# A change to a kernel

A Trainium2 kernel in raw Bass. Each change is traced through the code before it is run; then its result is given, and at the end why.

## The inputs

From the reference program:

~~~python
kernel_name = 'mk_flamingo_gated_d1_seqx_r4_973ce6'
~~~

The reference program's inputs, by name, type and shape:

~~~text
x: float32 [32, 256, 256]
ctx_1024: float32 [32, 256, 256]
g_xattn: float32 [1]
g_ffn: float32 [1]
L0_xattn_Wq: float32 [256, 256]
L0_xattn_bq: float32 [256]
L0_xattn_Wk: float32 [256, 256]
L0_xattn_bk: float32 [256]
L0_xattn_Wv: float32 [256, 256]
L0_xattn_bv: float32 [256]
L0_xattn_Wo: float32 [256, 256]
L0_xattn_bo: float32 [256]
L0_ffn_kernel: bfloat16 [256, 256]
L0_ffn_input_scale: float32 [1]
L0_ffn_kernel_scale: float32 [1]
L0_ffn_bias: bfloat16 [256]
~~~

## The kernel

This version passes the check below. Parts that the changes do not touch are left out, as marked.

~~~python
from contextlib import ExitStack
import concourse.bass as bass
from concourse import mybir
ALU = mybir.AluOpType
ACT = mybir.ActivationFunctionType
AX = mybir.AxisListType
BF16 = mybir.dt.bfloat16
F32 = mybir.dt.float32
I32 = mybir.dt.int32
P = 128
NB = 32
TOK = 256
E = 256
D = 16
NJ = E // D
EC = E // P
TT = TOK // P
TOPK = 64
GH = 8
GT = 2 * GH
RING = 4
OPS = 3
MASKS = 4
PARTS = 3
SPLITS = 96
EPS = 1e-5
BIG = 3.0e38
DROP = 2.0 ** 100
Q_LEVELS = (0, 0, 1, 1, 0, 2)
K_LEVELS = (0, 1, 0, 1, 2, 0)
ROUNDS = TOPK // 8
GUIDES = 4
ACT_TILES = 15
AIM = 60.5
WINDOW = 8
START = 0.25
SLOPE = 0.0040 / 2
NO_POINT = 1000.0
QUARTER = GT // GUIDES
MASK_LAG, MIX_LAG = 2, 4
def at(count):
    return max(count, 0) if isinstance(count, int) else count
def head_of(g, n):
    return 4 * (n % 4) + 2 * g + n // 4
def earlier(b, p, u, g, n, lag, before):
    if n >= lag:
        return b, p, u, g, n - lag
    if before:
        return (b, p, u, 0, n + GH - lag) if g else (b - 1, 1 - p, (u - 1) % OPS, 1, n + GH - lag)
    return None
def build(nc, x, ctx_in, g_x, g_f, Wq, bq, Wk, bk, Wv, bv, Wo, bo, fk, s_in, s_k, fb, out):
    with ExitStack() as stack:
        def sb(name, shape, dt=F32):
            return stack.enter_context(nc.sbuf_tensor(name, shape, dt))
        def ps(name, shape, dt=F32):
            return stack.enter_context(nc.psum_tensor(name, shape, dt))
        def sem(name):
            return stack.enter_context(nc.semaphore(name))
# ... lines 59 to 69 left out
        v_aug = [sb(f"v_aug{p}", [P, 2 * NJ, 2 * D]) for p in range(2)]
        score_sb = sb("score_sb", [P, RING, GT, TOK])
        mx = sb("mx", [P, RING, GT])
        top = sb("top", [P, 2 * GT])
        topT = sb("topT", [P, 2 * GT])
        top_rest = sb("top_rest", [P, 2 * GT])
        parts = sb("parts", [P, PARTS, 2 * GT], BF16)
        thr = sb("thr", [P, RING, GT])
        max8 = sb("max8", [P, 8])
        X = [sb(f"X{k}", [P, 2, GT]) for k in range(2)]
        A = [sb(f"A{k}", [P, 2, GT]) for k in range(2)]
        B = [sb(f"B{k}", [P, 2, GT]) for k in range(2)]
        AB = sb("AB", [P, 2, GT])
# ... lines 83 to 96 left out
        masked = sb("masked", [P, QUARTER, TOK])
        work = masked[:, 0:2, :]
        final_count = sb("final_count", [P, GT])
        following = sb("following", [P, GT, 1 + WINDOW])
# ... lines 101 to 115 left out
        bv_row = sb("bv_row", [1, E])
        unfit = sb("unfit", [P, MASKS, 2, TOK], BF16)
        pT_sb = sb("pT_sb", [P, 2, 2 * TOK])
        o_sb = sb("o_sb", [P, NJ, 4 * D])
# ... lines 120 to 133 left out
        fbias_sb = masked[:, 2, :].bitcast(BF16).rearrange("p (t e) -> p t e", e=E)
        w_raw = score_sb[:, RING - 1, 0:EC, :]
        wT = [sb(f"wT{k}", [P, EC, E]) for k in range(4)]
        b_col = sb("b_col", [P, 3, EC])
# ... lines 138 to 158 left out
        ps_e = ps("ps_e", [P, 2, 512])
# ... lines 160 to 205 left out
        s_copied = sem("scores_copied")
        s_step = sem("selection_steps")
        s_sel = sem("selected")
        s_P = sem("masks_ready")
        s_T = sem("exponents_in_psum")
        s_PT = sem("probs_ready")
        s_top = sem("maxima_gathered")
# ... lines 213 to 239 left out
        def carry(eng):
            eng.sem_inc(s_carrier, 1)
# ... lines 242 to 244 left out
        QK_MOVES = len(Q_LEVELS) * 16
        O_MOVES = (EC + 1) * 16
        V_MOVES = NJ * 16
        M_MOVES = 4 * PARTS * 16
        q_scr = nc.dram_tensor("q_scr", (3, E, TOK), BF16).ap()
        k_scr = nc.dram_tensor("k_scr", (3, E, TOK), BF16).ap()
        v_scr = nc.dram_tensor("v_scr", (TOK, E), F32).ap()
        o_scr = nc.dram_tensor("o_scr", (2 * D, NJ, TOK), F32).ap()
        r_scr = nc.dram_tensor("r_scr", (NJ, TOK), F32).ap()
        CONSTANTS = 36 + OPS
        def one_run(ap):
            return ap.rearrange("j (a k) -> (j a) k", k=NJ * TOK // P)
        def one(ap, b):
            return ap[bass.ds(b, 1)].rearrange("b p t e -> p (b t) e")
        def schedule(eng, batch):
            for b in range(4):
                batch(b, b % 2, b % OPS, lambda d, b=b: 0 <= b + d < NB)
            with eng.Fori(4, NB - 4, 2 * OPS) as start:
                i = nc.s_assert_within(start, 4, NB - 4 - 2 * OPS,
                                       skip_runtime_bounds_check_because="the loop's last start is one stride below its end")
                for k in range(2 * OPS):
                    batch(i + k, k % 2, (4 + k) % OPS, lambda d: True)
            for b in range(NB - 4, NB):
                batch(b, b % 2, b % OPS, lambda d, b=b: 0 <= b + d < NB)
        block = stack.enter_context(nc.Block())
        @block.sync
        def _(sp):
            def load_front(b):
                sp.wait_ge(s_xn[0], at(b))
                carry(sp)
                sp.dma_start(x_in[:], one(x_dram, b)).then_inc(s_x, 16)
                sp.wait_ge(s_ft, at(b))
                carry(sp)
                sp.dma_start(ctx_sb[:], one(ctx_dram, b)).then_inc(s_ctx, 16)
            def move_operands(b):
                for k, (scr, levels, stored, moved) in enumerate(((q_scr, Q_LEVELS, s_qd, s_qm),
# ... lines 281 to 287 left out
                    if k == 0:
                        sp.wait_ge(s_kh, at(b))
                    else:
                        sp.wait_ge(s_qh, b + 1)
                    carry(sp)
# ... lines 293 to 296 left out
            def move_values(b, p):
# ... lines 298 to 305 left out
                carry(sp)
                with nc.allow_non_contiguous_dma(reason="one key row of a head is 64 bytes"):
                    by_block = v_scr.rearrange("(h t) (j d) -> j t h d", t=D, d=D)
                    for j in range(NJ):
# ... lines 310 to 312 left out
            def move_maxima(b, u):
                sp.wait_ge(s_pk, 5 * b + 5)
                carry(sp)
                sp.wait_ge(s_T, at(16 * (b - OPS + 1)))
                carry(sp)
                for k in range(PARTS):
                    row = qs[u][SPLITS + k:SPLITS + k + 1].rearrange("o h (a c j) t -> o c (h a) (j t)", a=2, c=4)
                    for c in range(4):
                        sp.dma_start(row[:, c], parts[32 * c:32 * c + 32, k, :]).then_inc(s_mr, 16)
# ... lines 322 to 351 left out
            def store(b, p):
                sp.wait_ge(s_res, b + 1)
                carry(sp)
                sp.dma_start(one(out_dram, b), x_res[p][:]).then_inc(s_out, 16)
                sp.wait_ge(s_out, 16 * (b + 1))
                carry(sp)
# ... lines 358 to 392 left out
        def _(pool):
# ... lines 394 to 398 left out
            nc.gpsimd.tensor_copy(identb[:], ident[:]).then_inc(s_id, 1)
            nc.gpsimd.tensor_scalar(dropb[:], ident[:], -DROP, None, ALU.mult).then_inc(s_id, 1)
            for u in range(OPS):
                pool.wait_ge(s_id, 4 + u)
# ... lines 403 to 428 left out
            def layernorm(b, k, src, dst):
                pool.wait_ge(s_mv[k], b + 1)
                carry(pool)
                nc.gpsimd.tensor_scalar(var[k][:], mv[k][:, :, 1], EPS, None, ALU.add).then_inc(s_ln[k], 1)
                pool.wait_ge(s_ln[k], 4 * b + 1)
                nc.gpsimd.tensor_tensor(rstd[k][:], var[k][:], half_c[:], ALU.pow).then_inc(s_ln[k], 1)
# ... lines 435 to 437 left out
                carry(pool)
                nc.gpsimd.tensor_scalar(nmr[k][:], nmr[k][:], -1.0, None, ALU.mult).then_inc(s_ln[k], 1)
                pool.wait_ge(s_ln[k], 4 * b + 4)
                carry(pool)
                for t in range(TT):
                    ins = nc.gpsimd.tensor_scalar(dst[:, t, :], src[:, t, :], rstd[k][:, t:t + 1], nmr[k][:, t:t + 1],
                                                  ALU.mult, ALU.add)
                ins.then_inc(s_xn[k], 1)
            def front_layernorm(b):
                pool.wait_ge(s_ft, at(b))
                layernorm(b, 0, x_in, xn_sb)
# ... lines 449 to 470 left out
            def operands_by_head(b, u, k):
                pool.wait_ge((s_qm, s_km)[k], QK_MOVES * (b + 1))
                carry(pool)
                pool.wait_ge(s_T, at(16 * (b - OPS + 1)))
                carry(pool)
                nc.gpsimd.tensor_copy((qs, ks)[k][u][0:SPLITS].rearrange("d h j t -> d j h t"),
                                      rows[:].rearrange("d j (h t) -> d j h t", t=D)).then_inc((s_qh, s_kh)[k], 1)
            def gather_maxima(b, p):
                pool.wait_ge(s_copied, 16 * b + 16)
                carry(pool)
                nc.gpsimd.tensor_copy(top[:].rearrange("p (a g j) -> p g a j", a=4, j=2),
                                      mx[:, 2 * p:2 * p + 2, :].rearrange("p s (c a j) -> p (s c) a j", c=2, j=2)).then_inc(s_top, 1)
# ... lines 483 to 497 left out
            def normalise_attention(b, p):
                pool.wait_ge(s_xr, 16 * (b + 1))
                for t in range(TT):
                    ins = nc.gpsimd.tensor_tensor(x_res[p][:, t, :], x_res[p][:, t, :], bo_row[:], ALU.add)
                ins.then_inc(s_xg, 1)
                pool.wait_ge(s_rb, 16 * EC * (b + 1))
                pool.wait_ge(s_Om, O_MOVES * (b + 1))
                nc.gpsimd.tensor_tensor(attT[:], attT[:], recT[:], ALU.mult).then_inc(s_norm, 1)
            def second_layernorm(b, p):
                pool.wait_ge(s_y, at(b))
                carry(pool)
                layernorm(b, 1, x_res[p], xb_sb)
            def round_tokens(b):
                pool.wait_ge(s_mg, b + 1)
                nc.gpsimd.tensor_tensor(ysum_sb, y_sb[:], magic_sb[:], ALU.add).then_inc(s_add, 1)
                pool.wait_ge(s_add, b + 1)
                pool.wait_ge(s_qt, at(b))
                nc.gpsimd.tensor_tensor(xq_sb[:], ysum_sb, magic_sb[:], ALU.subtract).then_inc(s_q, 1)
# ... lines 516 to 548 left out
        def _(pe):
# ... lines 550 to 559 left out
            def front_transposes(b):
                pe.wait_ge(s_xn[0], b + 1)
                pe.wait_ge(s_ctx, 16 * b + 16)
                pe.wait_ge(s_pv, at(b))
                pe.wait_ge(s_pe, at(2 * b))
                for dst, src in ((ps_a, xn_sb), (ps_b, ctx_sb)):
                    for c in range(EC):
                        for t in range(TT):
                            ins = nc.tensor.transpose(dst[:, c * TOK + t * P:c * TOK + t * P + P],
                                                      src[:, t, c * P:c * P + P], ident[:])
                ins.then_inc(s_ft, 1)
            def project(b, k):
                if k == 0:
                    pe.wait_ge(s_fe, 2 * b + 2)
                dst, src = ((ps_a, xT), (ps_b, cT))[k]
                for oc in range(EC):
                    for ic in range(EC):
                        ins = nc.tensor.matmul(dst[:, oc * TOK:(oc + 1) * TOK], wT[k][:, ic, oc * P:oc * P + P],
                                               src[:, ic, :], start=(ic == 0), stop=(ic == EC - 1))
                ins.then_inc(s_fp, 1)
            def project_values(b):
                pe.wait_ge(s_pe, 2 * b + 1)
                for t in range(TT):
                    for ic in range(EC):
                        nc.tensor.matmul(ps_a[:, t * E:(t + 1) * E], cT[:, ic, t * P:(t + 1) * P], wT[2][:, ic, :],
                                         start=(ic == 0), stop=False)
                    ins = nc.tensor.matmul(ps_a[:, t * E:(t + 1) * E], ones_r[:], bv_row[:], start=False, stop=True)
                ins.then_inc(s_fv, 1)
            def scores(b, u, g, n):
                H = 16 * b + GH * g + n
                h = head_of(g, n)
                if g == 0 and n == 0:
                    pe.wait_ge(s_qh, b + 1)
                    pe.wait_ge(s_kh, b + 1)
                pe.wait_ge(s_copied, at(H - 1))
                for jh in range(2):
                    ins = nc.tensor.matmul(ps_s[:, n % 2, jh * TOK:(jh + 1) * TOK],
                                           qs[u][0:SPLITS, h, 8 * jh:8 * jh + 8, :].rearrange("d j t -> d (j t)"),
                                           ks[u][0:SPLITS, h, :, :].rearrange("d j t -> d (j t)"), start=True, stop=True)
                ins.then_inc(s_S, 1)
            def exponents(b, p, u, g, n):
                H = 16 * b + GH * g + n
                h = head_of(g, n)
                if g == 0 and n == 0:
                    pe.wait_ge(s_mr, M_MOVES * (b + 1))
                pe.wait_ge(s_P, H + 1)
                pe.wait_ge(s_PT, at(H - 1))
                for kc in range(2):
                    nc.tensor.matmul(ps_e[:, n % 2, kc * TOK:(kc + 1) * TOK],
                                     ks[u][:, h, 8 * kc:8 * kc + 8, :].rearrange("d j t -> d (j t)"),
                                     qs[u][:, h, :, :].rearrange("d j t -> d (j t)"), start=True, stop=False)
                    for jh in range(2):
                        ins = nc.tensor.matmul(ps_e[:, n % 2, kc * TOK + jh * P:kc * TOK + jh * P + P],
                                               unfit[:, n % MASKS, jh, kc * P:kc * P + P], dropb[:], start=False, stop=(jh == 1))
                ins.then_inc(s_T, 1)
            def mix(b, p, u, g, n):
                H = 16 * b + GH * g + n
# ... lines 617 to 628 left out
            def out_project(b, sums):
                pe.wait_ge(s_norm, b + 1)
                pe.wait_ge(s_load, 2 * sums)
                pe.wait_ge(s_f, at(b))
                for t in range(TT):
                    for c in range(EC):
                        ins = nc.tensor.matmul(ps_x[:, t * E:(t + 1) * E], attT[:, c, t * P:t * P + P], wT[3][:, c, :],
                                               start=(c == 0), stop=(c == EC - 1))
                ins.then_inc(s_op, 1)
            def ffn_transposes(b, sums):
                pe.wait_ge(s_load, 2 * sums)
                pe.wait_ge(s_x1, b + 1)
                pe.wait_ge(s_q, b + 1)
                for c in range(EC):
                    for t in range(TT):
                        ins = nc.tensor.transpose(ps_xb[:, c * TOK + t * P:c * TOK + t * P + P],
                                                  xq_sb[:, t, c * P:c * P + P], identb[:])
                ins.then_inc(s_qt, 1)
            def ffn_matmul(b):
                pe.wait_ge(s_qe, b + 1)
                pe.wait_ge(s_kq, 1)
                for t in range(TT):
                    for c in range(EC):
                        ins = nc.tensor.matmul(ps_x[:, t * E:(t + 1) * E], xqT[:, c, t * P:t * P + P], kq_sb[:, c, :],
                                               start=(c == 0), stop=(c == EC - 1))
                ins.then_inc(s_fm, 1)
            def sum_unsure(i, updated, fed):
                pe.wait_ge(s_x1, at(updated))
                pe.wait_ge(s_f, at(fed))
                pe.wait_ge(s_flag, i + 1)
                nc.tensor.matmul(ps_x[0:1, 0:GT], ones_c[:], unsure_b[:], start=True, stop=True).then_inc(s_fsum, 1)
# ... lines 660 to 665 left out
            for g in range(2):
                for n in range(GH):
                    scores(0, 0, g, n)
            scores(1, 1, 0, 0)
            def mix_stage(b, p, u, g, n, before):
                h = earlier(b, p, u, g, n, MASK_LAG, before)
                if h:
                    exponents(*h)
                h = earlier(b, p, u, g, n, MIX_LAG, before)
                if h:
                    mix(*h)
            def batch(b, p, u, has):
                for g in range(2):
                    mb, mp, mu, mg = (b - 1, 1 - p, (u - 1) % OPS, 1) if g == 0 else (b, p, u, 0)
                    mixes = g == 1 or has(-1)
                    if mixes:
                        sum_unsure(2 * mb + mg, b - 2, b - 2 if g else b - 3)
                    for n in range(GH):
                        if has(1) and (g, n) != (1, GH - 1):
                            scores(b + 1, (u + 1) % OPS, *divmod(GH * g + n + 1, GH))
                        if has(2) and (g, n) == (1, GH - 1):
                            scores(b + 2, (u + 2) % OPS, 0, 0)
                        if mixes:
                            mix_stage(mb, mp, mu, mg, n, has(-1))
                        if has(1) and (g, n) == (0, 0):
                            project_values(b + 1)
# ... lines 692 to 705 left out
            LAST = (NB - 1) % OPS
            for n in range(GH):
                mix_stage(NB - 1, 1, LAST, 1, n, True)
                if n == 3:
# ... lines 710 to 712 left out
                if n == 7:
                    out_project(NB - 2, 2 * NB)
            for n in range(GH - MASK_LAG, GH):
                exponents(NB - 1, 1, LAST, 1, n)
                mix(NB - 1, 1, LAST, 1, n - MASK_LAG)
            for n in range(GH - MASK_LAG, GH):
                mix(NB - 1, 1, LAST, 1, n)
            for b in (NB - 2, NB - 1):
# ... lines 721 to 725 left out
        def _(act):
            for k in range(4):
                act.wait_ge(s_wps, k + 1)
                nc.scalar.copy(wT[k][:].rearrange("p c e -> p (c e)"), ps_a[:]).then_inc(s_wev, 1)
            act.wait_ge(s_small, 16 * 11)
            nc.scalar.activation(tg[:], gates[:], ACT.Tanh).then_inc(s_tanh, 1)
            def evacuate_front(b):
                act.wait_ge(s_ft, b + 1)
                act.wait_ge(s_fp, at(2 * b))
                act.wait_ge(s_fv, at(b))
                nc.scalar.copy(xT[:].rearrange("p c t -> p (c t)"), ps_a[:]).then_inc(s_fe, 1)
                nc.scalar.copy(cT[:].rearrange("p c t -> p (c t)"), ps_b[:]).then_inc(s_fe, 1)
            def evacuate_projection(b, k):
                act.wait_ge(s_fp, 2 * b + k + 1)
                act.wait_ge(s_sp, at(10 * (b - 1) + 5 + 5 * k))
                src = (ps_a, ps_b)[k]
                for c in range(EC):
                    ins = nc.scalar.activation(proj[k][:, c, :], src[:, c * TOK:(c + 1) * TOK], ACT.Identity,
                                               bias=b_col[:, k, c:c + 1], scale=(D ** -0.5 if k == 0 else 1.0))
                ins.then_inc(s_pe, 1)
            def evacuate_values(b):
                act.wait_ge(s_fv, b + 1)
                act.wait_ge(s_vd, at(16 * b))
                nc.scalar.copy(proj[2][:].rearrange("p t e -> p (t e)"), ps_a[:]).then_inc(s_pv, 1)
            def guide_counts(i, slot, r):
                act.wait_ge(s_cnt, at(GUIDES * i + r))
                act.wait_ge(s_thr, GUIDES * i + r + 1)
                for t in range(ACT_TILES):
                    ins = nc.scalar.activation(act_junk[:, t, :], score_sb[:, slot, t, :], ACT.Sign, scale=-1.0,
                                               bias=X[slot % 2][:, 0, t:t + 1], accum_out=count[slot % 2][:, t:t + 1])
                ins.then_inc(s_cnt, 1)
            def exps(i, n):
                H = GH * i + n
                act.wait_ge(s_T, H + 1)
                act.wait_ge(s_PV, at(H - 1))
                nc.scalar.activation(pT_sb[:, n % 2, :], ps_e[:, n % 2, :], ACT.Exp).then_inc(s_PT, 1)
            def evacuate_mixed(b, g, half):
                if g == 0 and half == 0:
                    act.wait_ge(s_Om, at(O_MOVES * b))
                act.wait_ge(s_PV, 16 * b + 8 * g + 4 * half + 4)
                q = 2 * g + half
                nc.scalar.copy(o_sb[:, :, D * q:D * q + D],
                               ps_o[:, half * TOK:(half + 1) * TOK].rearrange("p (j t) -> p j t", t=D)).then_inc(s_O, 1)
            def evacuate_quantised(b):
                act.wait_ge(s_qt, b + 1)
                act.wait_ge(s_fm, at(b))
                nc.scalar.copy(xqT[:].rearrange("p c t -> p (c t)"), ps_xb).then_inc(s_qe, 1)
            def evacuate_ffn(b):
                act.wait_ge(s_fm, b + 1)
                act.wait_ge(s_fb, at(b))
                nc.scalar.activation(f_sb[:].rearrange("p t e -> p (t e)"), ps_x[:], ACT.Copy, scale=oscl[:]).then_inc(s_f, 1)
            act.wait_ge(s_init, 3)
            act.wait_ge(s_id, CONSTANTS)
            for b in range(2):
                evacuate_front(b)
                evacuate_projection(b, 0)
                evacuate_projection(b, 1)
                if b == 0:
                    evacuate_values(0)
            def mixing(b, p, u, g, n, before):
                if n % 4 == 0 and before:
                    done = earlier(b, p, u, g, n, GH, before)
                    evacuate_mixed(done[0], done[3], n // 4)
                h = earlier(b, p, u, g, n, MIX_LAG, before)
                if h:
                    exps(2 * h[0] + h[3], h[4])
            def batch(b, p, u, has):
                for g in range(2):
                    mb, mp, mu, mg = (b - 1, 1 - p, (u - 1) % OPS, 1) if g == 0 else (b, p, u, 0)
                    mixes = g == 1 or has(-1)
                    guided = g == 0 or has(1)
                    for r in range(GUIDES):
                        if guided:
                            guide_counts(2 * b + g + 1, (2 * p + g + 1) % RING, r)
                        for n in (2 * r, 2 * r + 1):
                            if mixes:
                                mixing(mb, mp, mu, mg, n, has(-1))
                            if has(1) and (g, n) == (0, 2):
                                evacuate_values(b + 1)
                            if has(2) and (g, n) == (0, 4):
                                evacuate_front(b + 2)
                            if has(2) and (g, n) == (0, 6):
                                evacuate_projection(b + 2, 0)
                            if has(2) and (g, n) == (1, 0):
                                evacuate_projection(b + 2, 1)
                            if has(-3) and (g, n) == (0, 5):
                                evacuate_quantised(b - 3)
                            if has(-3) and (g, n) == (0, 7):
                                evacuate_ffn(b - 3)
            for r in range(GUIDES):
                guide_counts(0, 0, r)
            schedule(act, batch)
            LAST = (NB - 1) % OPS
            for n in range(GH):
                mixing(NB - 1, 1, LAST, 1, n, True)
                if n == 5:
                    evacuate_quantised(NB - 3)
                if n == 7:
                    evacuate_ffn(NB - 3)
            evacuate_mixed(NB - 1, 1, 0)
            for n in range(GH - MIX_LAG, GH):
                exps(2 * NB - 1, n)
            evacuate_mixed(NB - 1, 1, 1)
            for b in (NB - 2, NB - 1):
                evacuate_quantised(b)
                evacuate_ffn(b)
        @block.vector
        def _(dve):
            def moments(b, k, src):
                dve.wait_ge(s_xn[k], at(b))
                for t in range(TT):
                    nc.vector.bn_stats(stat6[k][:, t, :], src[:, t, :]).then_inc(s_bn[k], 1)
                dve.wait_ge(s_bn[k], at(TT * b + TT))
                carry(dve)
                for t in range(TT):
                    ins = nc.vector.bn_aggr(mv[k][:, t, :], stat6[k][:, t, :])
                ins.then_inc(s_mv[k], 1)
            def front_moments(b):
                dve.wait_ge(s_x, 16 * (b + 1))
                moments(b, 0, x_in)
            front_moments(0)
            dve.wait_ge(s_small, 16 * 11)
            nc.vector.tensor_scalar(b_col[:, 0, :], b_col[:, 0, :], D ** -0.5, None, ALU.mult).then_inc(s_init, 1)
            nc.vector.tensor_tensor(oscl[:], scl[:, 0:1], scl[:, 1:2], ALU.mult).then_inc(s_init, 1)
            dve.wait_ge(s_tanh, 1)
            nc.vector.tensor_scalar(bo_row[:], bo_row[:], tg[:, 0:1], None, ALU.mult).then_inc(s_init, 1)
            nc.vector.reciprocal(rscl[:], scl[:]).then_inc(s_init, 1)
            dve.wait_ge(s_init, 4)
            def exponent(dst, src):
                return nc.vector.tensor_scalar(dst.bitcast(I32), src.bitcast(I32), 0x7F800000, None, ALU.bitwise_and)
            def magnitude(dst, src):
                return nc.vector.tensor_scalar(dst.bitcast(I32), src.bitcast(I32), 0x7FFFFFFF, None, ALU.bitwise_and)
            def magic(dst):
                return nc.vector.tensor_scalar(dst, dst, 2.0 ** -6, 1.5 * 2.0 ** 20, ALU.max, ALU.mult)
            def link(ins, value):
                ins.then_inc(s_init, 1)
                dve.wait_ge(s_init, at(value))
            link(nc.vector.tensor_scalar(y_sb[:], fk_sb[:], rscl[:, 1:2], None, ALU.mult), 5)
            link(exponent(magic_sb[:], y_sb[:]), 6)
            link(magic(magic_sb[:]), 7)
            link(nc.vector.tensor_tensor(set_sb, y_sb[:], magic_sb[:], ALU.add), 8)
            link(nc.vector.tensor_tensor(y_sb[:], set_sb, magic_sb[:], ALU.subtract), 9)
            link(magnitude(yabs_sb, y_sb[:]), 10)
            link(nc.vector.tensor_scalar(set_sb, yabs_sb, 448.0, 3.0e38, ALU.is_gt, ALU.mult), 11)
            link(nc.vector.tensor_scalar(set_sb, set_sb, 3.0e38, None, ALU.mult), 12)
            link(nc.vector.tensor_tensor(magic_sb[:], set_sb, set_sb, ALU.subtract), 13)
            nc.vector.tensor_tensor(kq_sb[:], y_sb[:], magic_sb[:], ALU.add).then_inc(s_kq, 1)
            dve.wait_ge(s_kq, 1)
            def copy_scores(i, slot, n, jh):
                H = GH * i + n
                if jh == 0:
                    dve.wait_ge(s_S, H + 1)
                t = 2 * n + jh
                ins = nc.vector.tensor_scalar(score_sb[:, slot, t, :], ps_s[:, n % 2, jh * TOK:(jh + 1) * TOK], 0.0, None, ALU.add, ALU.max, accum_out=mx[:, slot, t:t + 1])
                if jh == 1:
                    ins.then_inc(s_copied, 1)
            def start_thresholds(i, slot):
                x = X[slot % 2]
                dve.wait_ge(s_copied, GH * i + GH)
                carry(dve)
                dve.wait_ge(s_thr, at(GUIDES * i))
                carry(dve)
                nc.vector.tensor_scalar(x[:, 0, :], mx[:, slot, :], START, None, ALU.mult).then_inc(s_thr, 1)
                nc.vector.memset(A[slot % 2][:], NO_POINT)
                nc.vector.memset(B[slot % 2][:], -NO_POINT).then_inc(s_t0, 1)
                dve.wait_ge(s_t0, i + 1)
                carry(dve)
            def guide_counts(i, slot, r):
                dve.wait_ge(s_thr, GUIDES * i + r + 1)
                for t in range(ACT_TILES, GT):
                    ins = nc.vector.scalar_tensor_tensor(dve_junk[:, t - ACT_TILES, :], score_sb[:, slot, t, :],
                                                         X[slot % 2][:, 0, t:t + 1], minus_twos[:].to_broadcast([P, TOK]), ALU.is_gt, ALU.mult, accum_out=count[slot % 2][:, t:t + 1])
                ins.then_inc(s_dcnt, 1)
            def update_thresholds(i, slot, r):
# ... lines 900 to 908 left out
                dve.wait_ge(s_upd, 1)
                nc.vector.tensor_scalar(above[:], off, 0.0, None, ALU.is_gt)
                nc.vector.tensor_scalar(below[:], off, 0.0, None, ALU.is_le)
                nc.vector.tensor_tensor(square[:], x[:, 1, :], x[:, 1, :], ALU.mult)
                nc.vector.scalar_tensor_tensor(newton[:], x[:, 1, :], SLOPE, mx[:, slot, :], ALU.mult,
# ... lines 914 to 917 left out
                nc.vector.copy_predicated(hi_side[:], below[:], x[:])
                nc.vector.tensor_tensor(newton[:], newton[:], x[:, 0, :], ALU.add)
                if r:
                    nc.vector.tensor_scalar(far_f[:], square[:], (WINDOW - 1) ** 2 + 0.5, None, ALU.is_gt)
                nc.vector.tensor_scalar(far[:], square[:], (WINDOW - 1) ** 2 + 0.5, None, ALU.is_gt).then_inc(s_upd, 1)
                yield
                dve.wait_ge(s_upd, 3)
# ... lines 925 to 933 left out
                nc.vector.tensor_tensor(product[:], AB[:, 0, :], lo_side[:, 1, :], ALU.mult)
                nc.vector.scalar_tensor_tensor(both[:], AB[:, 1, :], -NO_POINT + TOK, far_f[:], ALU.is_gt,
                                               ALU.mult).then_inc(s_upd, 1)
                yield
# ... lines 938 to 945 left out
                if r < GUIDES - 1:
                    ins.then_inc(s_thr, 1)
                    dve.sem_clear(s_upd)
                else:
                    ins.then_inc(s_upd, 1)
                    yield
                    dve.wait_ge(s_upd, 8)
                    dve.sem_clear(s_upd)
            FINAL = 2 * GT + GUIDES + 7
            def final_tiles(i, slot, q):
# ... lines 956 to 962 left out
                for k, t in enumerate(tiles):
                    nc.vector.tensor_scalar(masked[:, k, :], score_sb[:, slot, t, :], X[slot % 2][:, 0, t:t + 1], None,
                                            ALU.is_gt, ALU.add, accum_out=final_count[:, t:t + 1]).then_inc(s_fin, 1)
                yield
                dve.wait_ge(s_fin, base + QUARTER)
                scores = score_sb[:, slot, q * QUARTER:(q + 1) * QUARTER, :]
                nc.vector.scalar_tensor_tensor(masked[:], masked[:], -BIG, scores,
                                               ALU.mult, ALU.add).then_inc(s_fin, 1)
                yield
                dve.wait_ge(s_fin, base + QUARTER + 1)
# ... lines 973 to 975 left out
            def final_thresholds(i, slot):
                base = FINAL * i + 2 * GT + GUIDES + 1
                dve.wait_ge(s_fin, base)
                counts = final_count[:].rearrange("p (t o) -> p t o", o=1).to_broadcast([P, GT, WINDOW])
                places = ranks[:].rearrange("p (o r) -> p o r", o=1).to_broadcast([P, GT, WINDOW])
                nc.vector.tensor_tensor(place[:], counts, places, ALU.is_equal).then_inc(s_fin, 1)
                yield
                dve.wait_ge(s_fin, base + 1)
                nc.vector.tensor_tensor(pick[:], place[:], following[:, :, 0:WINDOW], ALU.mult).then_inc(s_fin, 1)
                nc.vector.tensor_tensor(pick65[:], place[:], following[:, :, 1:1 + WINDOW], ALU.mult).then_inc(s_fin, 1)
                yield
                dve.wait_ge(s_fin, base + 3)
                nc.vector.tensor_reduce(s64[:], pick[:], AX.X, ALU.add).then_inc(s_fin, 1)
                nc.vector.tensor_reduce(s65[:], pick65[:], AX.X, ALU.add).then_inc(s_fin, 1)
                yield
                dve.wait_ge(s_fin, base + 5)
                nc.vector.tensor_copy(thr[:, slot, :], s64[:]).then_inc(s_fin, 1)
                nc.vector.tensor_tensor(unsure_b[:], s64[:], s65[:], ALU.is_le).then_inc(s_flag, 1)
            def select_tile(slot, t):
                s = score_sb[:, slot, bass.ds(t, 1), :].rearrange("p o k -> p (o k)")
                rest_of = work[:, 0, :]
                by_token = "p (j t) -> p t j"
                nc.vector.tensor_scalar(thr[:, slot, bass.ds(t, 1)], thr[:, slot, bass.ds(t, 1)], 0.0, -BIG / 2,
                                        ALU.mult, ALU.add)
                nc.vector.tensor_copy(rest_of.rearrange("p (t j) -> p t j", t=D), s.rearrange(by_token, t=D)).then_inc(s_step, 1)
                for r in range(ROUNDS):
                    dve.wait_ge(s_step, 2 * r + 1)
                    nc.vector.max(max8[:], rest_of).then_inc(s_step, 1)
                    dve.wait_ge(s_step, 2 * r + 2)
                    nc.vector.match_replace(rest_of, max8[:], rest_of, -BIG).then_inc(s_step, 1)
                dve.wait_ge(s_step, 2 * ROUNDS + 1)
                nc.vector.tensor_scalar(work[:, 1, :], work[:, 0, :], -BIG / 2, -BIG, ALU.is_gt, ALU.mult).then_inc(s_step, 1)
                dve.wait_ge(s_step, 2 * ROUNDS + 2)
                nc.vector.tensor_tensor(s.rearrange(by_token, t=D), s.rearrange(by_token, t=D),
                                        work[:, 1, :].rearrange("p (t j) -> p t j", t=D), ALU.add).then_inc(s_step, 1)
                dve.wait_ge(s_step, 2 * ROUNDS + 3)
                dve.sem_clear(s_step)
            def read_unsure(i):
                dve.wait_ge(s_fsum, i + 1)
                carry(dve)
                nc.vector.tensor_scalar(unsure_f[:, 0:GT], ps_x[0:1, 0:GT], 0.0, None, ALU.add, ALU.add,
                                        accum_out=unsure_f[:, GT:GT + 1]).then_inc(s_load, 1)
            def convert_unsure(i):
                dve.wait_ge(s_load, 2 * i + 1)
                carry(dve)
                nc.vector.tensor_copy(unsure_i[:], unsure_f[:, GT:GT + 1]).then_inc(s_load, 1)
            def settle(i, slot):
                dve.wait_ge(s_load, 2 * i + 2)
                carry(dve)
                total = dve.value_load(unsure_i[0:1, 0:1], min_val=0, max_val=GT * P)
                with dve.If(total > 0):
                    done = [0]
                    def step(ins):
                        done[0] += 1
                        ins.then_inc(s_step, 1)
                        dve.wait_ge(s_step, done[0])
                    step(nc.vector.tensor_scalar(marked[:, 0:GT], unsure_f[:, 0:GT], 0.0, None, ALU.is_gt, ALU.add,
                                                 accum_out=marked[:, GT:GT + 1]))
                    step(nc.vector.tensor_tensor(marked[:, 0:GT], marked[:, 0:GT], numbers[:], ALU.mult))
                    step(nc.vector.max(listed[:, 0:8], marked[:, 0:GT]))
                    step(nc.vector.match_replace(unsure_f[:, 0:GT], listed[:, 0:8], marked[:, 0:GT], 0.0))
                    step(nc.vector.max(listed[:, 8:16], unsure_f[:, 0:GT]))
                    step(nc.vector.tensor_copy(listed_i[:, 0:GT], listed[:]))
                    step(nc.vector.tensor_copy(listed_i[:, GT:GT + 1], marked[:, GT:GT + 1]))
                    dve.sem_clear(s_step)
                    tiles = dve.value_load(listed_i[0:1, GT:GT + 1], min_val=1, max_val=GT)
                    with dve.Fori(0, tiles) as k:
                        t = dve.value_load(listed_i[0:1, bass.ds(k, 1)], min_val=1, max_val=GT)
                        select_tile(slot, t - 1)
                dve.sem_inc(s_sel, 1)
            def masks_of(i, slot, n, jh):
                H = GH * i + n
                if jh == 0:
                    dve.wait_ge(s_T, at(H - MASKS + 1))
                t = 2 * n + jh
                ins = nc.vector.tensor_scalar(unfit[:, n % MASKS, jh, :], score_sb[:, slot, t, :], thr[:, slot, t:t + 1], None,
                                              ALU.is_lt)
                if jh == 1:
                    ins.then_inc(s_P, 1)
            def transpose_maxima(b):
                dve.wait_ge(s_top, b + 1)
                dve.wait_ge(s_pk, at(5 * b))
                nc.vector.transpose(topT[:], top[:]).then_inc(s_topT, 1)
            def invert(b):
                dve.wait_ge(s_Om, O_MOVES * (b + 1))
                dve.wait_ge(s_rd, at(16 * b))
                nc.vector.reciprocal(rec_sb[:], den_sb[:]).then_inc(s_rec, 1)
            def update_residual(b, p):
                dve.wait_ge(s_op, b + 1)
                dve.wait_ge(s_xg, b + 1)
                for t in range(TT):
                    ins = nc.vector.scalar_tensor_tensor(x_res[p][:, t, :], ps_x[:, t * E:(t + 1) * E], tg[:, 0:1],
                                                         x_res[p][:, t, :], ALU.mult, ALU.add)
                ins.then_inc(s_x1, 1)
                dve.wait_ge(s_x1, b + 1)
                moments(b, 1, x_res[p])
            def prepare_rounding(b, masked_free):
                dve.wait_ge(s_xn[1], b + 1)
                dve.wait_ge(s_q, at(b))
                nc.vector.tensor_scalar(y_sb[:], xb_sb[:], rscl[:, 0:1], None, ALU.mult).then_inc(s_y, 1)
                dve.wait_ge(s_y, b + 1)
                exponent(magic_sb[:], y_sb[:]).then_inc(s_yb, 1)
                dve.wait_ge(s_yb, b + 1)
                magic(magic_sb[:]).then_inc(s_mg, 1)
                dve.wait_ge(s_fin, masked_free)
                magnitude(yabs_sb, y_sb[:]).then_inc(s_nan, 1)
                dve.wait_ge(s_nan, 5 * b + 1)
                nc.vector.tensor_reduce(rowmax[:], yabs_sb, AX.X, ALU.max).then_inc(s_nan, 1)
                dve.wait_ge(s_nan, 5 * b + 2)
                nc.vector.tensor_scalar(nanrow[:], rowmax[:], 464.0, 3.0e38, ALU.is_gt, ALU.mult).then_inc(s_nan, 1)
                dve.wait_ge(s_nan, 5 * b + 3)
                nc.vector.tensor_scalar(nanrow[:], nanrow[:], 3.0e38, None, ALU.mult).then_inc(s_nan, 1)
                dve.wait_ge(s_nan, 5 * b + 4)
                nc.vector.tensor_tensor(rowmax[:], nanrow[:], nanrow[:], ALU.subtract).then_inc(s_nan, 1)
            def finish(b, p, masked_free):
                dve.wait_ge(s_f, b + 1)
                dve.wait_ge(s_fin, masked_free)
                dve.wait_ge(s_nan, 5 * b + 5)
                for t in range(TT):
                    ins = nc.vector.scalar_tensor_tensor(fbias_sb[:, t, :], f_sb[:, t, :], rowmax[:, t:t + 1], fb_row[:],
                                                         ALU.add, ALU.add)
                ins.then_inc(s_fb, 1)
                dve.wait_ge(s_fb, b + 1)
                nc.vector.scalar_tensor_tensor(x_res[p][:], fbias_sb, tg[:, 1:2], x_res[p][:],
                                               ALU.mult, ALU.add).then_inc(s_res, 1)
                dve.wait_ge(s_res, b + 1)
                carry(dve)
            front_moments(1)
            for i in range(2):
                for n in range(GH):
                    copy_scores(i, i, n, 0)
                    copy_scores(i, i, n, 1)
# ... lines 1108 to 1117 left out
            def batch(b, p, u, has):
                for g in range(2):
                    i = 2 * b + g
                    slot = 2 * p + g
                    ahead = (slot + 1) % RING
                    fresh = (slot + 2) % RING
                    mixed = (slot - 1) % RING
                    mixes = g == 1 or has(-1)
                    guided = g == 0 or has(1)
                    for r in range(GUIDES):
                        finals = final_tiles(i, slot, r)
                        next(finals)
                        if guided:
                            guide_counts(i + 1, ahead, r)
                        if r == 0 and mixes:
                            read_unsure(i - 1)
                        if has(1):
                            copy_scores(i + 2, fresh, 2 * r, 0)
                        next(finals)
                        if r == 0 and mixes:
                            convert_unsure(i - 1)
                        if has(1):
                            copy_scores(i + 2, fresh, 2 * r, 1)
                        next(finals, None)
                        if r == 0 and mixes:
                            settle(i - 1, mixed)
                        if r == 0:
                            masks, of, at_slot, first = has(-1), i - 2, fresh, GH - MASK_LAG
                        else:
                            masks, of, at_slot, first = mixes, i - 1, mixed, 2 * r - MASK_LAG
                        if masks:
                            for jh in range(2):
                                masks_of(of, at_slot, first, jh)
                        last = r == GUIDES - 1
                        if last and has(1):
                            for jh in range(2):
                                copy_scores(i + 2, fresh, 2 * r + 1, jh)
                            start_thresholds(i + 2, fresh)
                        steps = update_thresholds(i + 1, ahead, r) if guided else iter(())
                        ending = final_thresholds(i, slot) if last else iter(())
                        next(steps, None)
                        for jh in range(2):
                            next(ending, None)
                            if masks:
                                masks_of(of, at_slot, first + 1, jh)
                            next(steps, None)
                        for jh in range(2):
                            next(ending, None)
                            if has(1) and not last:
                                copy_scores(i + 2, fresh, 2 * r + 1, jh)
                            next(steps, None)
                        for _ in ending:
                            next(steps, None)
                        for _ in steps:
                            pass
                        if (g, r) == (0, 0):
                            transpose_maxima(b)
                        if has(-3) and (g, r) == (0, 0):
                            prepare_rounding(b - 3, FINAL * i + 2 * QUARTER + 2)
                        if has(-2) and (g, r) == (0, 0):
                            invert(b - 2)
                        if has(-3) and (g, r) == (1, 0):
                            finish(b - 3, 1 - p, FINAL * i + 2 * QUARTER + 2)
                        if has(-2) and (g, r) == (1, 2):
                            update_residual(b - 2, p)
                        if has(3) and (g, r) == (1, 1):
                            front_moments(b + 3)
            schedule(dve, batch)
            read_unsure(2 * NB - 1)
            convert_unsure(2 * NB - 1)
            settle(2 * NB - 1, RING - 1)
            dve.wait_ge(s_fin, FINAL * 2 * NB)
            for n in range(GH - MASK_LAG, GH):
                for jh in range(2):
                    masks_of(2 * NB - 2, RING - 2, n, jh)
            prepare_rounding(NB - 3, FINAL * 2 * NB)
            invert(NB - 2)
            for n in range(GH):
                for jh in range(2):
                    masks_of(2 * NB - 1, RING - 1, n, jh)
            finish(NB - 3, 1, FINAL * 2 * NB)
            update_residual(NB - 2, 0)
            prepare_rounding(NB - 2, FINAL * 2 * NB)
            invert(NB - 1)
            finish(NB - 2, 0, FINAL * 2 * NB)
            update_residual(NB - 1, 1)
            prepare_rounding(NB - 1, FINAL * 2 * NB)
            finish(NB - 1, 1, FINAL * 2 * NB)
INS = ['x', 'ctx_1024', 'g_xattn', 'g_ffn', 'L0_xattn_Wq', 'L0_xattn_bq', 'L0_xattn_Wk', 'L0_xattn_bk', 'L0_xattn_Wv',
       'L0_xattn_bv', 'L0_xattn_Wo', 'L0_xattn_bo', 'L0_ffn_kernel', 'L0_ffn_input_scale', 'L0_ffn_kernel_scale',
       'L0_ffn_bias']
def kernel(**inputs):
    import numpy as _np
    import concourse.bacc as _bacc
    from concourse import mybir as _mybir
    from concourse.bass_utils import run_bass_kernel_spmd as _run
    nc = _bacc.Bacc("TRN2", target_bir_lowering=False, num_devices=1)
    arrays, args = {}, []
    for name in INS:
        a = _np.ascontiguousarray(inputs[name])
        arrays[f"in_{name}"] = a
        args.append(nc.dram_tensor(f"in_{name}", a.shape, _mybir.dt.from_np(a.dtype), kind="ExternalInput").ap())
    args.append(nc.dram_tensor("out_0", (NB, TOK, E), F32, kind="ExternalOutput").ap())
# ... lines 1221 to 1224 left out
~~~

## The check

Each version is built for the chip and then run in the instruction-level simulator with its race detector on. The run must end, and the outputs must be finite and agree with the reference within bounds. A version can fail by a data race, a semaphore race, a deadlock, NaN or inf, wrong values, a read of memory that it has not written, or a refusal by the build. The simulator fills memory that was never written with NaN and refuses most reads of bytes that still belong to an earlier tile.

## Change 1, to the kernel above

~~~diff
--- before.py
+++ after.py
@@ -754,6 +754,15 @@
                     ins = nc.scalar.activation(act_junk[:, t, :], score_sb[:, slot, t, :], ACT.Sign, scale=-1.0,
                                                bias=X[slot % 2][:, 0, t:t + 1], accum_out=count[slot % 2][:, t:t + 1])
                 ins.then_inc(s_cnt, 1)
+            def masks_of(i, slot, n):
+                H = GH * i + n
+                act.wait_ge(s_sel, i + 1)
+                act.wait_ge(s_T, at(H - MASKS + 1))
+                for jh in range(2):
+                    t = 2 * n + jh
+                    ins = nc.scalar.activation(unfit[:, n % MASKS, jh, :], score_sb[:, slot, t, :], ACT.Relu, scale=-1.0,
+                                               bias=thr[:, slot, t:t + 1])
+                ins.then_inc(s_P, 1)
             def exps(i, n):
                 H = GH * i + n
                 act.wait_ge(s_T, H + 1)
@@ -799,6 +808,7 @@
                             guide_counts(2 * b + g + 1, (2 * p + g + 1) % RING, r)
                         for n in (2 * r, 2 * r + 1):
                             if mixes:
+                                masks_of(2 * mb + mg, 2 * mp + mg, n)
                                 mixing(mb, mp, mu, mg, n, has(-1))
                             if has(1) and (g, n) == (0, 2):
                                 evacuate_values(b + 1)
@@ -817,6 +827,7 @@
             schedule(act, batch)
             LAST = (NB - 1) % OPS
             for n in range(GH):
+                masks_of(2 * NB - 1, RING - 1, n)
                 mixing(NB - 1, 1, LAST, 1, n, True)
                 if n == 5:
                     evacuate_quantised(NB - 3)
@@ -875,6 +886,7 @@
                 H = GH * i + n
                 if jh == 0:
                     dve.wait_ge(s_S, H + 1)
+                    dve.wait_ge(s_P, at(H - RING * GH + 1))
                 t = 2 * n + jh
                 ins = nc.vector.tensor_scalar(score_sb[:, slot, t, :], ps_s[:, n % 2, jh * TOK:(jh + 1) * TOK], 0.0, None, ALU.add, ALU.max, accum_out=mx[:, slot, t:t + 1])
                 if jh == 1:
@@ -1043,15 +1055,6 @@
                         t = dve.value_load(listed_i[0:1, bass.ds(k, 1)], min_val=1, max_val=GT)
                         select_tile(slot, t - 1)
                 dve.sem_inc(s_sel, 1)
-            def masks_of(i, slot, n, jh):
-                H = GH * i + n
-                if jh == 0:
-                    dve.wait_ge(s_T, at(H - MASKS + 1))
-                t = 2 * n + jh
-                ins = nc.vector.tensor_scalar(unfit[:, n % MASKS, jh, :], score_sb[:, slot, t, :], thr[:, slot, t:t + 1], None,
-                                              ALU.is_lt)
-                if jh == 1:
-                    ins.then_inc(s_P, 1)
             def transpose_maxima(b):
                 dve.wait_ge(s_top, b + 1)
                 dve.wait_ge(s_pk, at(5 * b))
@@ -1141,13 +1144,6 @@
                         next(finals, None)
                         if r == 0 and mixes:
                             settle(i - 1, mixed)
-                        if r == 0:
-                            masks, of, at_slot, first = has(-1), i - 2, fresh, GH - MASK_LAG
-                        else:
-                            masks, of, at_slot, first = mixes, i - 1, mixed, 2 * r - MASK_LAG
-                        if masks:
-                            for jh in range(2):
-                                masks_of(of, at_slot, first, jh)
                         last = r == GUIDES - 1
                         if last and has(1):
                             for jh in range(2):
@@ -1158,8 +1154,6 @@
                         next(steps, None)
                         for jh in range(2):
                             next(ending, None)
-                            if masks:
-                                masks_of(of, at_slot, first + 1, jh)
                             next(steps, None)
                         for jh in range(2):
                             next(ending, None)
@@ -1187,14 +1181,8 @@
             convert_unsure(2 * NB - 1)
             settle(2 * NB - 1, RING - 1)
             dve.wait_ge(s_fin, FINAL * 2 * NB)
-            for n in range(GH - MASK_LAG, GH):
-                for jh in range(2):
-                    masks_of(2 * NB - 2, RING - 2, n, jh)
             prepare_rounding(NB - 3, FINAL * 2 * NB)
             invert(NB - 2)
-            for n in range(GH):
-                for jh in range(2):
-                    masks_of(2 * NB - 1, RING - 1, n, jh)
             finish(NB - 3, 1, FINAL * 2 * NB)
             update_residual(NB - 2, 0)
             prepare_rounding(NB - 2, FINAL * 2 * NB)
~~~

### Trace

1. The hunks, in order.
 - ACT gains `masks_of(i, slot, n)`: waits on `s_sel` and `s_T`, reads `score_sb` and `thr`, writes `unfit` with Relu, increments `s_P`.
 - ACT's `batch` calls it before `mixing`.
 - ACT's tail calls it for unit 2*NB-1, slot RING-1.
 - DVE's `copy_scores` gains a wait on `s_P`.
 - DVE loses its `masks_of`, with its `s_T` wait and `s_P` increment.
 - DVE's `batch` loses the choice of masks and both call sites, and its tail loses two loops of masks.

2. Coverage. Let i = 2b+g. ACT's stage i has `2 * mb + mg` = i-1. Stage 0 has no mixes (`has(-1)` is false). Stage 1 masks unit 0, stage 33 masks unit 32, stage 63 masks unit 62, and the tail masks unit 63. The slot `2 * mp + mg` gives 0 for unit 0, 0 for unit 32 (b=16, p=0) and 2 for unit 62; the tail's RING-1 = 3 is 63 mod 4. All 512 heads increment `s_P` once, in head order, and the PE's `s_P >= H + 1` keeps its meaning.

3. Operands. Relu computes relu(thr - s). Input fp32 in SBUF, bias a [P, 1] fp32 column in SBUF, output bf16 in SBUF: all legal for ScalarE, which the Trainium skill describes as func(scale*in + bias) with one rounding of the affine. A key at the threshold gives exactly 0, as `is_lt` did; a smaller key gives a positive number. For scores near 1 the least gap is about 2^-24, bf16 keeps that exponent, and times 2^100 it is 2^76, so Exp gives 0. Ordinary tiles therefore select the same keys.

4. Do tiles that went through `select_tile` survive? There thr becomes -BIG/2 = -1.5e38 and a dropped score is s - 3e38. Relu gives about 1.5e38, finite in bf16. A kept score gives relu(-1.5e38 - s) = 0. The PE then multiplies 1.5e38 by -DROP = -1.27e30, which is beyond fp32: -inf in `ps_e`. Off the diagonal `dropb` is 0 and 1.5e38 is finite, so no 0*inf occurs. The sum with the finite exponent stays -inf, and the Trainium skill gives Exp of -inf as 0. `pT_sb` is then 0, the same weight as before, and no NaN follows. This is an intermediate infinity only where `total > 0`; whether the drawn inputs reach it is not printed. It stays as a risk, not a wrong value.

5. Is `thr` written before ACT reads it? `final_thresholds` ends with `tensor_copy(thr...)`, then `unsure_b` with `s_flag`. The PE waits `s_flag`, raises `s_fsum`; DVE's `read_unsure` waits it, `convert_unsure` follows on `s_load`, and `settle` waits `s_load >= 2*i+2` before `dve.sem_inc(s_sel, 1)`. That increment is a sequencer one, so what matters is what DVE had waited for. In the loop, `final_tiles(i, slot, 0)` also waits `s_fin` at `base + QUARTER` before settle(i-1), although base itself is left out. In the tail the `s_fin` wait comes after settle(63), but the `s_flag` chain covers it, VectorE being strict FIFO and the flag being raised by the later instruction. If the branch is taken, `select_tile` waits `s_step` at 2*ROUNDS+3 after its last score write. `s_sel >= i + 1` thus closes thr and scores alike.

6. Ring of `unfit`. Head H writes slot n%4, last read by exponents H-4. `s_T >= H - 3` is reached when that head has finished: H=4 waits 1, H=100 waits 97, H=511 waits 508. Correct.

7. Ring of `score_sb`. DVE no longer reads the scores itself for masks, so overwriting needs ACT. Unit 4 head 0 has H=32 and waits `s_P >= 1`, the mask of unit 0 head 0; H=31 waits 0; H=511 waits 480. The head in the same slot four units back is the one counted, both jh tiles included, since only the second raises `s_P`. `thr[:, slot]` is rewritten later still, after all eight such waits. Both write-after-read pairs are held.

8. Can the new waits close a circle? DVE stage i copies (i+2, n) and needs masks (i-2, n), made at ACT stage i-1, position n. ACT there needs settle(i-2), from DVE stage i-1 r=0, and `s_T` of (i-2, n-4), from PE position n-2. Nothing reaches forward to DVE stage i. Within stage i, ACT position 0 needs settle(i-1), which needs PE's `sum_unsure(i-1)` at that stage's start; the PE gets there after mix (i-2, 3), fed by exps at ACT stage i-1, position 7. Guide counts for r=0 are issued before the masks, so the ACT counts that DVE's update at r=0 waits for do not hang on settle. For r=2, ACT first passes position 3, which needs exponents (i-2, 7), at PE position 1. That needs scores (i+2, 2), whose copy wait is (i+2, 0), done in DVE r=0. No circle.

9. Does the PE gain one? At position n it needs masks (i-1, n-2), from ACT position n-2, while `s_PT` already asks for exps (i-1, n-4), from ACT position n. The new demand is weaker. In the tail, masks_of(63, 0) waits `s_sel >= 64`. The PE's `sum_unsure(63)` is in left-out lines; formerly DVE settled unit 63 before masking (62, 6), which PE tail position 0 needed, so that sum came before it.

10. Waits gone with the blocks: only DVE's `s_T`. `qs`/`ks` reuse waits `s_T` on SP and Pool themselves; `ps_e` is guarded by `s_PT`. `s_P` now has one raising engine and `s_sel` one, with no printed clear, so no wait can be met by a mixture of increments. DVE's `unsure_b` rewrite is ordered by its own `s_fsum` wait.

11. Weighing. No race, circle or missing head appears. The riskiest new access is ACT's read of thr and scores, closed by `act.wait_ge(s_sel, i + 1)`; the overwrite is closed by `dve.wait_ge(s_P, at(H - RING * GH + 1))`. The remaining doubt is the -inf of step 4, which Exp turns into the intended 0, unless the simulator objects to it on the way. The forecast is a pass, with E as the leading alternative.

Verdict before the run: it passes the check (chance of passing: 72 in 100).

### Result

The version produced NaN or inf.

~~~text
NonfiniteError: ps_e has 24576 nonfinite elements, 37.5%
~~~

## Trying a fix

Step 4 found this overflow. One tile out of `select_tile` drops 192 of 256 keys per partition, and 128 * 192 = 24576, which is 37.5% of one 128 by 512 half of `ps_e`. The check refuses -inf before Exp can use it.

~~~diff
--- before.py
+++ after.py
@@ -27,4 +27,5 @@
 BIG = 3.0e38
 DROP = 2.0 ** 100
+PUSH = 2.0 ** 24
 Q_LEVELS = (0, 0, 1, 1, 0, 2)
 K_LEVELS = (0, 1, 0, 1, 2, 0)
@@ -1008,5 +1009,5 @@
                 rest_of = work[:, 0, :]
                 by_token = "p (j t) -> p t j"
-                nc.vector.tensor_scalar(thr[:, slot, bass.ds(t, 1)], thr[:, slot, bass.ds(t, 1)], 0.0, -BIG / 2,
+                nc.vector.tensor_scalar(thr[:, slot, bass.ds(t, 1)], thr[:, slot, bass.ds(t, 1)], 0.0, -PUSH / 2,
                                         ALU.mult, ALU.add)
                 nc.vector.tensor_copy(rest_of.rearrange("p (t j) -> p t j", t=D), s.rearrange(by_token, t=D)).then_inc(s_step, 1)
@@ -1017,5 +1018,5 @@
                     nc.vector.match_replace(rest_of, max8[:], rest_of, -BIG).then_inc(s_step, 1)
                 dve.wait_ge(s_step, 2 * ROUNDS + 1)
-                nc.vector.tensor_scalar(work[:, 1, :], work[:, 0, :], -BIG / 2, -BIG, ALU.is_gt, ALU.mult).then_inc(s_step, 1)
+                nc.vector.tensor_scalar(work[:, 1, :], work[:, 0, :], -BIG / 2, -PUSH, ALU.is_gt, ALU.mult).then_inc(s_step, 1)
                 dve.wait_ge(s_step, 2 * ROUNDS + 2)
                 nc.vector.tensor_tensor(s.rearrange(by_token, t=D), s.rearrange(by_token, t=D),
~~~

A dropped key now gives about 2^23, and 2^23 * 2^100 = 2^123 is finite in fp32; Exp still makes it 0. Kept keys give 0 while scores stay above -2^23. The -BIG marks of `match_replace` and their test are unchanged, as are all waits. What remains is a race or a wrong value that the early stop hid, most likely in the tail; that is a modest risk. Chance of passing: 82 in 100.

The patched version passed the check.

The pass confirms that the overflow was the fault and that nothing later failed for these inputs; the patched version was not run on a chip. It is a cure: the infinity is no longer formed, and the Relu mask on ACT stays whole, with no wait or overlap given up. Settled tiles now rely on scores within about 2^23 of zero. Threshold and push were changed together, so neither hunk was tested alone.

## Why change 1 failed

The rule comes from the check, which lists NaN or inf as a failure of its own: a nonfinite value on the way can end the run, as here, even where the next instruction would turn it into the intended weight.

Before the change, `ALU.is_lt` wrote 0 or 1 whatever the size of the sentinels, so the product with `dropb` was at most 2^100 in size.

On a chip, the Trainium skill gives Exp of -inf as 0, the intended weight, so likely only the checker objects; no chip was run.

The trace in hindsight. Step 4 worked out the overflow and then closed it because Exp returns 0, calling it "a risk, not a wrong value". Step 11 carried it as a doubt about whether the simulator objects. Harmless use by the next instruction was taken as enough, though the check as printed lists NaN or inf beside wrong values, and the value need not be an output.

Step 4 also left open whether `total > 0` is ever reached. The drawn inputs are not printed, but the settling branch stayed in the code beside the changed mask, and one settled tile suffices.

Step 3's claim that ordinary tiles select the same keys was argued only for scores near 1, where the least gap is about 2^-24. Smaller scores were not bounded. The pass of the patched version supports the claim for these inputs only.

The runs show no second fault against the steps on semaphores and slots.

To carry over. When a 0-or-1 mask becomes a distance that is later multiplied by a large constant, put the sentinel values of every rare branch through the product. Hold each intermediate, not only the final weight, to the finiteness check.
